# A change to a kernel

A Trainium2 kernel in raw Bass. Each change is traced through the code before it is run; then its result is given, and at the end why.

## The inputs

From the reference program:

~~~python
kernel_name = 'mk_flamingo_gated_d4_seqx_r8_05b618'
~~~

The reference program's inputs, by name, type and shape:

~~~text
x: float32 [8, 128, 128]
ctx_1024: float32 [8, 77, 128]
mask_BxSxS2_ik0: int32 [8, 128, 77]
mask_BxS2_if1: int32 [8, 77]
g_xattn: float32 [4]
g_ffn: float32 [4]
L0_xattn_Wq: float32 [128, 1024]
L0_xattn_Wk: float32 [128, 1024]
L0_xattn_Wv: float32 [128, 1024]
L0_xattn_Wo: float32 [1024, 128]
L0_ffn_w_router: float32 [8, 128]
L0_ffn_w_gate: float32 [256, 128]
L0_ffn_w_down: float32 [8, 128, 256]
L1_xattn_w_kv: float32 [128, 2048]
L1_xattn_w_q: float32 [128, 1024]
L1_xattn_w_out1: float32 [1024, 128]
L1_xattn_w_out2: float32 [128, 128]
L1_xattn_gamma: float32 [128]
L1_ffn_Wg: float32 [128, 8]
L1_ffn_bg: float32 [8]
L1_ffn_W1: float32 [8, 128, 256]
L1_ffn_b1: float32 [8, 256]
L1_ffn_W2: float32 [8, 256, 128]
L1_ffn_b2: float32 [8, 128]
L2_xattn_w_sim: float32 [384]
L2_xattn_b_sim: float32 [1]
L2_xattn_W_qv: float32 [512, 128]
L2_xattn_b_qv: float32 [128]
L2_ffn_gate_w: float32 [8, 128]
L2_ffn_gate_b: float32 [8]
L2_ffn_w1: float32 [8, 128, 512]
L2_ffn_b1: float32 [8, 512]
L2_ffn_w2: float32 [8, 512, 128]
L2_ffn_b2: float32 [8, 128]
L3_xattn_Wq: float32 [128, 128]
L3_xattn_Wk: float32 [128, 128]
L3_xattn_Wv: float32 [128, 128]
L3_xattn_Wo: float32 [128, 128]
L3_ffn_Wr: float32 [128, 8]
L3_ffn_br: float32 [8]
L3_ffn_ln_g: float32 [128]
L3_ffn_ln_b: float32 [128]
L3_ffn_W1: float32 [8, 128, 512]
L3_ffn_b1: float32 [8, 512]
L3_ffn_W2: float32 [8, 512, 128]
L3_ffn_b2: float32 [8, 128]
~~~

## The kernel

This version passes the check below. Parts that the changes do not touch are left out, as marked.

~~~python
from contextlib import ExitStack
import concourse.bass as bass
from concourse import mybir
F32 = mybir.dt.float32
F32R = mybir.dt.float32r
I32 = mybir.dt.int32
ALU = mybir.AluOpType
ACT = mybir.ActivationFunctionType
AX_X = mybir.AxisListType.X
B = 8
S = 128
D = 128
K = 77
H = 16
G = 4
NG = H // G
E = 8
# ... lines 18 to 23 stand in the diff
    def __init__(self, eng, sem):
        self.eng, self.sem, self.n = eng, sem, 0
# ... lines 26 to 35 left out
        self.fills, self.dh, self.scale, self.masked = fills, dh, scale, masked
        self.wide = dh == 64
# ... lines 38 to 51 left out
        for tick in range(NG):
# ... lines 53 to 63 left out
        return None if slot[0] in "XN" else self.BANK[slot[0]][slot[1] % len(self.BANK[slot[0]])]
# ... lines 65 to 67 left out
        base = self.start[bank] + self.first[bank]
        if isinstance(step, int):
            return base + sum(self.bank(s) == bank and self.there(s, e) for e in range(step) for s in self.slots)
        one = self.before(bank, 1)
        return (step - 1) * self.each[bank] + one
    def use(self, kind, n, b):
        slot = next(s for s in self.slots if s[:2] == (kind, n))
        step, bank = b + slot[2], self.bank(slot)
        if isinstance(step, int) and step < 0:
            return bank, self.start[bank] + sum(self.bank(("F", f)) == bank for f in range(n))
        earlier = [s for s in self.slots[:self.slots.index(slot)] if self.bank(s) == bank and self.there(s, step)]
        return bank, self.before(bank, step) + len(earlier)
# ... lines 80 to 88 left out
SHARED = 0
def build(nc, A, out):
    ctx = ExitStack()
    with ctx:
        def sb(name, shape, dt=F32):
            return ctx.enter_context(nc.sbuf_tensor(name, shape, dt))
        sems = {}
        def sem(name):
            if name not in sems:
                sems[name] = ctx.enter_context(nc.semaphore(name))
            return sems[name]
        P = [ctx.enter_context(nc.psum_tensor(f"bank{i}", [128, 512], F32)) for i in range(8)]
        x = sb("x", [S, B, D])
        xn = sb("xn", [S, B, D])
        xnT = sb("xnT", [D, B, S])
        cx = sb("cx", [K, B, D])
        cxT = sb("cxT", [D, B, K])
        ident = sb("ident", [128, 128])
        ones = sb("ones", [128, 128])
        upper = sb("upper", [128, 128])
        gates = sb("gates", [128, 8])
        tg = sb("tg", [128, 8])
        exponent = sb("exponent", [128, 8])
        stats = [sb(f"stats{i}", [128, B, 6]) for i in range(2)]
        mv = [sb(f"mv{i}", [128, B, 2]) for i in range(2)]
# ... lines 114 to 120 stand in the diff
        for n in ("L1o2", "L3q", "L3k", "L3v"):
# ... lines 122 to 138 left out
        va = [sb(f"va{j}", [K, H * 64]) for j in range(2)]
        va8 = [sb(f"va8{j}", [K, H, 32]) for j in range(2)]
        cb = [sb(f"cb{j}", [D, K]) for j in range(2)]
        k3 = sb("k3", [128, K])
        rope = [sb(f"rope{j}", [128, 2, 4, S]) for j in range(2)]
        sc = sb("sc", [S, NG, G, K])
        pr = sb("pr", [S, NG, G, K])
        pT = [sb(f"pT{g}", [K, G, S]) for g in range(NG)]
        mx = sb("mx", [S, NG, G])
        total = sb("total", [S, NG, G])
        rc = sb("rc", [S, NG, G])
        oT = [sb(f"oT{j}", [128, 8, S]) for j in range(2)]
        zT = sb("zT", [D, S])
# ... lines 152 to 163 stand in the diff
        tokens_high = sb("tokens_high", [D, B, S], F32R)
        tokens_low = sb("tokens_low", [D, B, S], F32R)
        w1_high = [sb(f"w1_high{j}", [D, 512], F32R) for j in range(2)]
        w1_low = [sb(f"w1_low{j}", [D, 512], F32R) for j in range(2)]
        lng = sb("lng", [D, 2])
        small = {n: sb(f"r_{n}", [128, B, E]) for n in
# ... lines 170 to 175 stand in the diff
        attended_context = qT[1]
# ... lines 177 to 186 left out
        filled = [sem(f"filled{i}") for i in range(8)]
        taken = [sem(f"taken{i}") for i in range(8)]
        uses, count, attn, ffn = {}, [0] * 8, {}, {}
        def plan_use(key, bank):
            uses[key] = (bank, count[bank])
            count[bank] += 1
        for b in range(B):
            plan_use(("cx", b), b)
        for n in range(4):
# ... lines 196 to 209 left out
            else:
                attn[n] = Attention(PROJECTIONS[n], 8 if n == 3 else 64, 8.0 ** -0.5 if n == 3 else 64.0 ** -0.5,
                                    n != 1, n == 1, SPREAD[n], count)
# ... lines 213 to 222 stand in the diff
                plan_use(("combT", n, 0), 6)
# ... lines 224 to 240 left out
        def out_use(n, i, q):
            after_b2 = isinstance(i, int) and n != SHARED
            return 4 + q % 2, 2 * i + (ffn[n][4 + q % 2] + q // 2 + after_b2)
        def fill(pe, use):
            if positive(use[1]):
                pe.wait_ge(taken[use[0]], use[1])
            return P[use[0]]
        def read(eng, use):
            eng.wait_ge(filled[use[0]], use[1] + 1)
            return P[use[0]]
        def after(eng, use):
            eng.wait_ge(taken[use[0]], use[1] + 1)
        block = ctx.enter_context(nc.Block())
        loads = {}
        def loaded(eng, group):
            eng.wait_ge(sem("ld_" + group), loads[group])
# ... lines 257 to 261 left out
        def want(group, dst, src):
            plan.append((group, dst, src))
            loads[group] = loads.get(group, 0) + 16
        for c_ in range(2):
# ... lines 266 to 297 left out
        for i in range(G):
            want("w3", w["L3o"][32 * i:32 * i + 8, :].rearrange("d (g n) -> d g n", g=NG),
                 A["L3_xattn_Wo"].rearrange("(g i d) n -> i d g n", g=NG, i=G)[i])
# ... lines 301 to 309 stand in the diff
        late_plan = [(w["L1q"][:, :], A["L1_xattn_w_q"]),
# ... lines 311 to 316 left out
        def _(sp):
            for group, dst, src in plan:
# ... lines 319 to 325 stand in the diff
                            if name == "w1":
                                sp.wait_ge(sem(f"w1_split{n}"), 2 * i + (j - 1))
                            elif name == "b1":
                                after(sp, hidden_use(n, i - 1, 2 * j + 1, HIDDEN_BLOCKS[n] - 1))
                            else:
                                sp.wait_ge(filled[5], 2 * i + (ffn[n][5] + j - 1))
# ... lines 332 to 342 stand in the diff
            return int(st in ("y1", "i3"))
        def norm_begin(v, c, st, lo, hi, src):
            o = own(st)
            for t in range(lo, hi):
                last = v.bn_stats(stats[o][:, t, :], src[:, t, :])
            c(last)
            for t in range(lo, hi):
                last = v.bn_aggr(mv[o][:, t, :], stats[o][:, t, :])
            c(last)
            v.tensor_scalar(ve[o][:, lo:hi], mv[o][:, lo:hi, 1], EPS, None, ALU.add).then_inc(sem(f"var_{st}"), hi - lo)
# ... lines 353 to 366 left out
        def norm_half(v, c, st, c_, src, dst):
            norm_begin(v, c, st, 4 * c_, 4 * c_ + 4, src)
            norm_end(v, st, 4 * c_, 4 * c_ + 4, src, dst)
# ... lines 370 to 384 left out
        def between_vector(v, c, n, place):
            norms = between_stages(n)
# ... lines 387 to 392 stand in the diff
                        c(v.scalar_tensor_tensor(yb[:, t, :], yb[:, t, :], mv[1][:, t, 0:1], gamma[:, :], ALU.subtract, ALU.mult))
# ... lines 394 to 421 stand in the diff
# ... lines 422 to 429 left out
        def turn_tensor(pe, st, c_, src):
            use = uses["turn", st, c_]
            bank = fill(pe, use)
            for t in range(4):
                pe.wait_ge(sem(f"out_{st}"), 4 * c_ + t + 1)
                last = nc.tensor.transpose(bank[:, t * S:(t + 1) * S], src[:, 4 * c_ + t, :], ident[:, :])
            last.then_inc(filled[use[0]], 1)
        def turn_scalar(a, st, c_, dst):
# ... lines 438 to 466 stand in the diff
            def step(s, parity):
# ... lines 468 to 488 left out
        def mha_tensor(pe, n):
# ... lines 490 to 528 left out
            def work(kind, g, b, j):
                if kind not in "XN":
# ... lines 531 to 558 left out
                    elif kind == "T":
                        pe.wait_ge(sem(f"weights{n}"), NG * b + (g + 1))
                        for i in range(G):
# ... lines 562 to 571 stand in the diff
                            last = nc.tensor.matmul(bank[32 * i:32 * i + 32, 0:S], va8[j][:, G * g + i, :], pT[g][:, i, :],
# ... lines 573 to 583 left out
                    last.then_inc(filled[use[0]], 1)
            def extra(s, tick):
                if (s, tick) == (1, NG - 1):
                    after(pe, uses["turn", f"a{n}", 1])
# ... lines 588 to 594 stand in the diff
                loaded(pe, "late")
# ... lines 596 to 604 left out
        def mha_vector(v, c, n):
# ... lines 606 to 641 left out
            def work(kind, g, b, j):
# ... lines 643 to 678 left out
                elif kind != "X":
                    use = m.use(kind, g, b)
                    if kind == "Y":
                        bank = read(v, use)
# ... lines 683 to 695 stand in the diff
                    c(v.tensor_scalar(bias0[:, :, :], maskI[:, :, :], 0, NEG, ALU.is_equal, ALU.mult))
                    v.wait_ge(sem("tg"), 1)
# ... lines 698 to 701 left out
        def mha_scalar(a, n):
# ... lines 703 to 724 left out
            def work(kind, g, b, j):
# ... lines 726 to 737 left out
                elif kind != "N":
                    use = m.use(kind, g, b)
                    if kind == "T":
                        bank = read(a, use)
                        nc.scalar.activation(pT[g][:, :, :], bank[0:K, :].rearrange("p (h t) -> p h t", h=G), ACT.Copy)\
# ... lines 743 to 753 stand in the diff
                    if kind == "Z":
                        bank = read(a, use)
                        nc.scalar.activation(zT[:, :], bank[:, 0:S], ACT.Relu).then_inc(taken[use[0]], 1)
# ... lines 757 to 923 left out
        def ffn_loop(eng, unit, biases=None):
# ... lines 925 to 931 left out
        def ffn_tensor(pe, n):
            blocks = HIDDEN_BLOCKS[n]
            width = 128 * blocks
            def hidden(i, q):
                j, c_ = part(i, q)
                if n != SHARED and (j, q) in ((0, 0), (1, 1), (1, 2)):
                    pe.wait_ge(sem(f"w1_split{n}"), 2 * i + (j + 1))
                if n != SHARED and isinstance(i, int) and i == 0:
                    pe.wait_ge(sem(f"tokens_split{n}"), 1)
                for nb in range(blocks):
                    use = hidden_use(n, i, q, nb)
                    bank = fill(pe, use)
                    block, half = slice(nb * 128, (nb + 1) * 128), slice(4 * c_, 4 * c_ + 4)
                    if n == SHARED:
                        last = nc.tensor.matmul(bank[:, :], wg[:, block], xnT[:, half, :], start=True, stop=True)
                    else:
                        nc.tensor.matmul(bank[:, :], w1_high[j][:, block], tokens_high[:, half, :], start=True, stop=False)
                        nc.tensor.matmul(bank[:, :], w1_high[j][:, block], tokens_low[:, half, :], start=False, stop=False)
                        last = nc.tensor.matmul(bank[:, :], w1_low[j][:, block], tokens_high[:, half, :], start=False, stop=True)
                    last.then_inc(filled[use[0]], 1)
            def outputs(i, q):
                j, c_ = part(i, q)
                h = hT[c_ if n == SHARED else q % 2]
                offset = 0 if n == SHARED else width
                if (j, q) in ((0, 0), (1, 1), (1, 2)):
                    pe.wait_ge(sem(f"ld_w2_{n}{j}"), 16 * i + 16)
                use = out_use(n, i, q)
                bank = fill(pe, use)
                for t in range(4):
                    for nb in range(blocks):
                        if n == SHARED:
                            if t == 0:
                                after(pe, hidden_use(n, 0, c_, nb))
                        elif t == 0:
                            after(pe, hidden_use(n, i, q, nb))
                        last = nc.tensor.matmul(bank[:, t * D:(t + 1) * D], h[:, nb, t * S:(t + 1) * S],
                                                we[n][j][:, offset + nb * D:offset + (nb + 1) * D],
                                                start=nb == 0, stop=nb == blocks - 1)
                last.then_inc(filled[use[0]], 1)
# ... lines 971 to 977 left out
            if n == 2:
                turn_first_half(pe, n)
# ... lines 980 to 989 stand in the diff
            if n == SHARED:
                hidden(0, 1)
                pe.wait_ge(sem("chosen"), 1)
# ... lines 993 to 1001 left out
            def biases():
# ... lines 1003 to 1005 left out
                        pe.wait_ge(sem("combined"), n + 1)
                    for t in range(4):
                        last = nc.tensor.transpose(bank[0:E, t * S:(t + 1) * S], small["cb"][:, 4 * c_ + t, :], ident[:, :])
                    last.then_inc(filled[6 + c_], 1)
                for c_ in range(2):
# ... lines 1011 to 1015 left out
                    last.then_inc(filled[4 + c_], 1)
# ... lines 1017 to 1023 stand in the diff
                    bank = read(a, use)
                    if n == SHARED:
                        nc.scalar.activation(hT[q % 2][:, nb, :], bank[:, :], func).then_inc(taken[use[0]], 1)
                    else:
                        j, at = part(i, q)[0], 2 * 128 * blocks + nb
                        if nb == 0 and (j, q) in ((0, 0), (1, 1), (1, 2)):
                            a.wait_ge(sem(f"ld_b1_{n}{j}"), 16 * i + 16)
                        nc.scalar.activation(hT[q % 2][:, nb, :], bank[:, :], func, bias=we[n][j][:, at:at + 1])\
                          .then_inc(taken[use[0]], 1)
            def unit(i, q):
                if q < 3:
                    hidden(i, q + 1)
                elif not isinstance(i, int):
# ... lines 1037 to 1045 stand in the diff
            else:
                def biases():
# ... lines 1048 to 1052 left out
        def ffn_vector(v, c, n):
            s3 = small
            def wide(tile):
                return tile[:, :].unsqueeze(2).to_broadcast([128, B, E])
            def first_largest(values, largest, chosen):
                c(v.tensor_tensor(s3["eq"][:, :, :], values[:, :, :], wide(largest), ALU.is_equal))
                c(v.tensor_tensor(s3["eq"][:, :, :], s3["eq"][:, :, :], s3["pri"][:, :, :], ALU.mult))
                c(v.tensor_reduce(col["km"][:, :], s3["eq"][:, :, :], AX_X, ALU.max))
                c(v.tensor_tensor(chosen[:, :, :], s3["eq"][:, :, :], wide(col["km"]), ALU.is_equal))
# ... lines 1062 to 1065 left out
                v.tensor_copy(s3["L"][:, :, :], logits).then_inc(taken[6], 1)
            else:
                v.tensor_tensor(s3["L"][:, :, :], logits, br[n][:, :].unsqueeze(1).to_broadcast([128, B, E]), ALU.add)\
                 .then_inc(taken[6], 1)
            after(v, use)
            c(v.tensor_reduce(col["m1"][:, :], s3["L"][:, :, :], AX_X, ALU.max))
# ... lines 1072 to 1084 stand in the diff
                v.tensor_tensor(s3["m"][:, :, :], s3["one1"][:, :, :], s3["one2"][:, :, :], ALU.add).then_inc(sem("chosen"), 1)
                v.wait_ge(sem("chosen"), n + 1)
                if n == SHARED:
                    c(v.tensor_tensor(s3["ex"][:, :, :], s3["ex"][:, :, :], wide(col["rz"]), ALU.mult))
                c(v.tensor_tensor(s3["ex"][:, :, :], s3["ex"][:, :, :], s3["m"][:, :, :], ALU.mult))
# ... lines 1090 to 1092 left out
                    v.scalar_tensor_tensor(s3["ex"][:, :, :], rank, CAPACITY + 0.5, s3["ex"][:, :, :], ALU.is_lt, ALU.mult)\
# ... lines 1094 to 1099 left out
                c(v.tensor_scalar(col["km"][:, :], col["km"][:, :], tg[:, 4 + n:5 + n], None, ALU.mult))
                v.tensor_tensor(s3["cb"][:, :, :], s3["ex"][:, :, :], wide(col["km"]), ALU.mult).then_inc(sem("combined"), 1)
            v.wait_ge(sem("combined"), n + 1)
            def unit(i, q):
# ... lines 1104 to 1113 left out
                for t in range(4):
                    tile = 4 * c_ + t
                    last = v.scalar_tensor_tensor(x[:, tile, :], bank[:, t * D:(t + 1) * D],
                                                  s3["cb"][:, tile, bass.ds(2 * i + j, 1)], x[:, tile, :], ALU.mult, ALU.add)
# ... lines 1118 to 1125 stand in the diff
                    bank = read(v, use)
                    v.wait_ge(taken[use[0]], use[1])
                    xs = x[:, 4 * c_:4 * c_ + 4, :]
                    v.tensor_tensor(xs, xs, bank[:, :].rearrange("p (t d) -> p t d", t=4), ALU.add).then_inc(taken[4 + c_], 1)
                if n == 1:
                    loaded(v, "w2")
                    v.tensor_scalar(c3[:, :, :], cxT[:, :, :], wsim[:, 2:3], wsim[:, 0:1], ALU.mult, ALU.add).then_inc(sem("c3"), 1)
                    v.tensor_scalar(c2[:, :, :], cxT[:, :, :], wsim[:, 1:2], None, ALU.mult).then_inc(sem("c3"), 1)
                if n == 2:
                    loaded(v, "w3")
# ... lines 1136 to 1141 stand in the diff
            g.memset(ident[:, :], 0.0).then_inc(sem("identity"), 1)
            g.memset(exponent[:, :], -0.5).then_inc(sem("identity"), 1)
            g.wait_ge(sem("identity"), 2)
            g.affine_select(out=ident[:, :], in_=ident[:, :], compare_op=ALU.not_equal, fill=1.0, base=0,
                            pattern=[[-1, 128]], channel_multiplier=1).then_inc(sem("identity"), 1)
# ... lines 1147 to 1169 left out
            g.affine_select(out=headmask[:, :], in_=headmask[:, :], compare_op=ALU.is_ge, fill=0.0, base=7,
                            pattern=[[8, H]], channel_multiplier=-1).then_inc(done, 1)
            g.wait_ge(done, 10 + E)
            g.wait_ge(sem("cleared"), 3)
# ... lines 1174 to 1191 stand in the diff
        CONSTANTS = 10 + E
        @block.tensor
        def _(pe):
# ... lines 1195 to 1199 left out
            for n in range(4):
                turn_tensor(pe, f"a{n}", 0, xn)
                if n == 2:
# ... lines 1203 to 1209 stand in the diff
            nc.scalar.activation(tg[:, :], gates[:, :], ACT.Tanh).then_inc(sem("tg"), 1)
# ... lines 1211 to 1213 left out
            for n in range(4):
# ... lines 1215 to 1220 left out
                if n == 0:
                    after(a, attn[0].use("Y", 0, B - 1))
                    for dst, src in late_plan:
# ... lines 1224 to 1231 stand in the diff
            for c_ in range(2):
# ... lines 1233 to 1235 left out
            for n in range(4):
# ... lines 1237 to 1239 left out
                if n == 2:
# ... lines 1241 to 1247 stand in the diff
    from concourse.bass_utils import run_bass_kernel_spmd as _run
# ... lines 1249 to 1283 left out
~~~

## The check

Each version is built for the chip and then run in the instruction-level simulator with its race detector on. The run must end, and the outputs must be finite and agree with the reference within bounds. A version can fail by a data race, a semaphore race, a deadlock, NaN or inf, wrong values, a read of memory that it has not written, or a refusal by the build. The simulator fills memory that was never written with NaN and refuses most reads of bytes that still belong to an earlier tile.

## Change 1, to the kernel above

~~~diff
--- before.py
+++ after.py
@@ -18,6 +18,11 @@
 HALF = 4 * S
 UNITS = 2 * E
 CAPACITY = 160
+TILES = B * S // 128 + E - 1
+REGION = B * S
+ROWS = E * REGION + 128
+CARGO = 2 * D + 2
+NOWHERE = 1.0e6
 NEG = -1.0e30
 EPS = 1e-5
 class Chain:
@@ -114,7 +119,10 @@
         ve = [sb(f"ve{i}", [128, B]) for i in range(2)]
         rstd = [sb(f"rstd{i}", [128, B]) for i in range(2)]
         w = {}
-        for n in ("L0q", "L0qs", "L0k", "L0ks", "L0v", "L0o"):
+        wide_weights = sb("wide_weights", [D, 4, H * 64])
+        for i, n in enumerate(("L0q", "L0k", "L0v", "L0o")):
+            w[n] = wide_weights[:, i, :]
+        for n in ("L0qs", "L0ks"):
             w[n] = sb(n, [D, H * 64])
         for n in "qkvo":
             w["L1" + n] = w["L0" + n]
@@ -152,12 +160,12 @@
         yb = sb("yb", [S, B, D])
         wr = {n: sb(f"wr{n}", [D, E]) for n in range(4)}
         br = {n: sb(f"br{n}", [128, E]) for n in (1, 2, 3)}
-        b2 = {n: sb(f"b2{n}", [E, D]) for n in (1, 2, 3)}
+        b2 = {n: sb(f"b2{n}", [E, D]) for n in (1, 2)}
         wg = sb("wg", [D, 2 * 128])
         row = {n: 2 * 128 * HIDDEN_BLOCKS[n] + HIDDEN_BLOCKS[n] if n else 2 * D for n in range(4)}
-        we = {n: [sb(f"we{n}{j}", [128, row[n]]) for j in range(2)] for n in range(4)}
+        we = {n: [sb(f"we{n}{j}", [128, row[n]]) for j in range(2)] for n in range(3)}
         EXPERT_PARTS = {0: {"w2": slice(0, row[0])}}
-        for n in (1, 2, 3):
+        for n in (1, 2):
             m = 128 * HIDDEN_BLOCKS[n]
             EXPERT_PARTS[n] = {"w1": slice(0, m), "b1": slice(2 * m, 2 * m + HIDDEN_BLOCKS[n]), "w2": slice(m, 2 * m)}
         hT = [sb(f"hT{j}", [128, 4, HALF]) for j in range(2)]
@@ -170,6 +178,28 @@
                  ("L", "L2", "ex", "eq", "one1", "one2", "pri", "cb", "m")}
         col = {n: sb(f"c_{n}", [128, B]) for n in ("m1", "m2", "z", "rz", "km", "s")}
         combT = sb("combT", [E, B, S])
+        cargo = sb("cargo", [S, B, CARGO])
+        arrived = cargo[:, :, D:2 * D]
+        counted = {n: sb(f"n_{n}", [128] + shape) for n, shape in
+                   (("base", [1, E]), ("thr", [E, 8]), ("tri", [E, E]), ("slot", [TILES, E]))}
+        integers = sb("integers", [128, TILES, E], I32)
+        route3 = {n: sb(f"t_{n}", [128] + shape) for n, shape in
+                  (("sum", [1, E]), ("over", [E, 8]), ("tiles", [E]), ("before", [E, E]), ("upto", [E]), ("past", [TILES, E]),
+                   ("cut", [TILES, E]), ("expert", [TILES]), ("gone", [TILES]), ("row", [TILES]), ("pos", [B, E]))}
+        position = sb("position", [128, B], I32)
+        table = sb("table", [128, 2 * TILES], I32)
+        far = sb("far", [128, ROWS // 128])
+        tile_b1 = sb("tile_b1", [128, 4, 4])
+        tile_row = sb("tile_row", [128, TILES], I32)
+        tile_w1 = [hT[0][:, k, :] for k in range(4)]
+        tile_hidden = [hT[1][:, k, :].rearrange("p (n t) -> p n t", n=4) for k in range(2)]
+        tile_in = [rope[0][:, :, :, :].rearrange("p a n t -> p (a n t)")[:, CARGO * k:CARGO * (k + 1)] for k in range(3)]
+        tile_xT = [rope[1][:, 0, k, :] for k in range(2)]
+        tile_sum = [rope[1][:, 0, 2 + k, :] for k in range(2)]
+        tile_out = [rope[1][:, 1, k, :] for k in range(3)]
+        tile_w2 = wide_weights[:, :, :].rearrange("p a (b f) -> p (a b) f", b=2)
+        tile_b2 = w["L0qs"][:, :].rearrange("p (e d) -> p e d", e=E)
+        sent = nc.dram_tensor("sent", (ROWS, CARGO), F32, kind="Internal").ap()
         c3 = sc[:, 0:2, :, :].rearrange("p a b k -> p (a b) k")
         c2 = sc[:, 2:4, :, :].rearrange("p a b k -> p (a b) k")
         aT = pT
@@ -213,10 +243,16 @@
                 count[:] = attn[n].end()
             for c_ in range(2):
                 plan_use(("turn", f"f{n}", c_), 6 + c_)
-            plan_use(("logits", n), 6)
             if n == 3:
                 for c_ in range(2):
-                    plan_use(("turn", "i3", c_), 4 + c_)
+                    plan_use(("logits", n, c_), 4 + c_)
+                    plan_use(("rank", n, c_), 6 + c_)
+                for i in range(TILES):
+                    plan_use(("tile_in", i), i % 2)
+                    plan_use(("tile_hidden", i), 2 + i % 2)
+                    plan_use(("tile_out", i), 4 + i % 2)
+                continue
+            plan_use(("logits", n), 6)
             if n == SHARED:
                 plan_use("rank", 7)
             else:
@@ -301,9 +337,8 @@
         want("w3", validI[:, :, :], A["mask_BxS2_if1"].rearrange("(a b) k -> a b k", a=1).to_broadcast([128, B, K]))
         want("f3", wr[3][:, :], A["L3_ffn_Wr"])
         want("f3", br[3][:, :], all_rows(A["L3_ffn_br"], E))
-        want("f3", b2[3][:, :], A["L3_ffn_b2"])
         want("f3", lng[:, :], A["L3_ffn_ln"])
-        for n in (1, 2, 3):
+        for n in (1, 2):
             for j in range(2):
                 for name, columns in EXPERT_PARTS[n].items():
                     want(f"{name}_{n}{j}", we[n][j][:, columns], A[f"L{n}_experts"][j][:, columns])
@@ -319,7 +354,16 @@
                 if group == "w3":
                     sp.wait_ge(sem("cleared"), 3)
                 sp.dma_start(dst, src).then_inc(sem("ld_" + group), 16)
-            for n in range(4):
+            for n in range(3):
+                if n == 1:
+                    sp.wait_ge(sem("far"), 1)
+                    sp.dma_start(sent.rearrange("(p j) c -> p j c", p=128)[:, :, CARGO - 1:CARGO], far[:, :].unsqueeze(2),
+                                 allow_slow_non_contiguous=True).then_inc(sem("unsent"), 16)
+                if n == 2:
+                    after(sp, attn[1].use("Y", 0, B - 1))
+                    sp.dma_start(tile_w2, A["L3_experts"][:, :, 512:1024].rearrange("e p f -> p e f")).then_inc(sem("ld_tile_w2"), 16)
+                    sp.dma_start(tile_b2, A["L3_ffn_b2"].rearrange("(a e) d -> a e d", a=1).to_broadcast([128, E, D]))\
+                      .then_inc(sem("ld_tile_b2"), 16)
                 with sp.Fori(1, E // 2) as i:
                     for j in range(2):
                         for name, columns in EXPERT_PARTS[n].items():
@@ -332,11 +376,30 @@
                             sp.dma_start(we[n][j][:, columns],
                                          A[f"L{n}_experts"][bass.ds(2 * i + j, 1), :, columns].rearrange("a p f -> (a p) f"))\
                               .then_inc(sem(f"ld_{name}_{n}{j}"), 16)
-            for c_ in range(2):
-                after(sp, out_use(3, E // 2 - 1, 2 * c_ + 1))
-                sp.dma_start(out[4 * c_:4 * c_ + 4].rearrange("b t d -> t b d"), x[:, 4 * c_:4 * c_ + 4, :])\
-                  .then_inc(sem("stored"), 16)
-            sp.wait_ge(sem("stored"), 32)
+            sp.wait_ge(sem("table"), 1)
+            expert = [sp.value_load(table[0:1, TILES + i:TILES + i + 1], min_val=0, max_val=E - 1) for i in range(TILES)]
+            start = [sp.value_load(table[0:1, i:i + 1], min_val=0, max_val=ROWS - 128) for i in range(TILES)]
+            def fetch_weights(i):
+                if i >= 4:
+                    after(sp, uses["tile_hidden", i - 4])
+                source = A["L3_experts"][bass.ds(expert[i], 1), :, :].rearrange("a p f -> (a p) f")
+                sp.dma_start(tile_w1[i % 4], source[:, 0:512]).then_inc(sem(f"ld_tile_w1{i % 4}"), 16)
+                sp.dma_start(tile_b1[:, i % 4, :], source[:, 1024:1028]).then_inc(sem(f"ld_tile_w1{i % 4}"), 16)
+            def fetch_tokens(i):
+                if i >= 3:
+                    sp.wait_ge(sem("tile_done"), i - 2)
+                sp.dma_start(tile_in[i % 3], sent[bass.ds(start[i], 128), :]).then_inc(sem(f"ld_tile_in{i % 3}"), 16)
+            for i in range(4):
+                fetch_weights(i)
+            sp.wait_ge(sem("sent"), 16 * B)
+            for i in range(3):
+                fetch_tokens(i)
+            for i in range(3, TILES):
+                if i + 1 < TILES:
+                    fetch_weights(i + 1)
+                fetch_tokens(i)
+            for k in range(3):
+                sp.wait_ge(sem(f"stored{k}"), 16 * ((TILES - k + 2) // 3))
         def one(tile, b):
             return tile[:, bass.ds(b, 1), :].rearrange("p a n -> p (a n)")
         def own(st):
@@ -387,6 +450,8 @@
             for where, stage, t in between_order(n):
                 if where != place:
                     continue
+                if n == 3 and (stage, t) == (1, B - 1):
+                    locate(v, c, 0)
                 if stage:
                     st = norms[stage - 1]
                     if st == "y1":
@@ -394,28 +459,27 @@
                         v.wait_ge(sem("rstd_y1"), t + 1)
                         c(v.scalar_tensor_tensor(x[:, t, :], yb[:, t, :], rstd[1][:, t:t + 1], x[:, t, :], ALU.mult, ALU.add))
                     else:
-                        src, dst = (xn, yb) if st == "i3" else (x, xn)
+                        src, dst = (xn, cargo[:, :, 0:D]) if st == "i3" else (arrived if n == 3 else x, xn)
                         norm_end(v, st, t, t + 1, src, dst)
                 if stage < len(norms):
                     st = norms[stage]
                     if st == "i3":
                         v.wait_ge(sem("out_f3"), t + 1)
-                    norm_begin(v, c, st, t, t + 1, {"y1": yb, "i3": xn}.get(st, x))
+                    norm_begin(v, c, st, t, t + 1, {"y1": yb, "i3": xn, "f3": arrived}.get(st, x))
         def between_pool(g, n):
             norms = between_stages(n)
             for _, stage, t in between_order(n):
-                if n != SHARED and (stage, t) == (0, B - 1):
+                if n in (1, 2) and (stage, t) == (0, B - 1):
                     split_tokens(g, n, 0)
                 if stage < len(norms):
                     norm_root(g, norms[stage], t, t + 1)
-            if n != SHARED:
+            if n in (1, 2):
                 split_tokens(g, n, 1)
         def split_tokens(g, n, c_):
-            src = attended_context if n == 3 else xnT
             g.wait_ge(*rooted[-1])
-            after(g, uses["turn", "i3" if n == 3 else f"f{n}", c_])
+            after(g, uses["turn", f"f{n}", c_])
             half = slice(4 * c_, 4 * c_ + 4)
-            g.tensor_tensor(tokens_low[:, half, :], src[:, half, :], tokens_high[:, half, :], ALU.subtract)\
+            g.tensor_tensor(tokens_low[:, half, :], xnT[:, half, :], tokens_high[:, half, :], ALU.subtract)\
              .then_inc(sem(f"tokens_split{n}"), 1)
         def split_expert(g, n, i, j):
             width = 128 * HIDDEN_BLOCKS[n]
@@ -438,29 +502,22 @@
             use = uses["turn", st, c_]
             bank = read(a, use)
             tiles = bank[:, :].rearrange("p (t s) -> p t s", t=4)
-            for to in (dst,) + ((tokens_high,) if st in ("f1", "f2", "i3") else ()):
-                to = to[:, 4 * c_:4 * c_ + 4, :]
-                if st == "i3":
-                    last = nc.scalar.activation(to, tiles, ACT.Identity, bias=lng[:, 1:2], scale=lng[:, 0:1])
-                else:
-                    last = nc.scalar.activation(to, tiles, ACT.Copy)
+            for to in (dst,) + ((tokens_high,) if st in ("f1", "f2") else ()):
+                last = nc.scalar.activation(to[:, 4 * c_:4 * c_ + 4, :], tiles, ACT.Copy)
             last.then_inc(taken[use[0]], 1)
         def turn_first_half(pe, n):
             turn_tensor(pe, f"f{n}", 0, xn)
-            if n == 3:
-                turn_tensor(pe, "i3", 0, yb)
         def take_first_half(a, n):
             turn_scalar(a, f"f{n}", 0, xnT)
-            if n == 3:
-                loaded(a, "f3")
-                turn_scalar(a, "i3", 0, attended_context)
         def route_half(pe, n, c_):
+            use = uses["logits", n, c_] if n == 3 else uses["logits", n]
             if c_ == 0:
                 loaded(pe, f"f{n}")
-                fill(pe, uses["logits", n])
+            if c_ == 0 or n == 3:
+                fill(pe, use)
             after(pe, uses["turn", f"f{n}", c_])
             for t in range(4 * c_, 4 * c_ + 4):
-                last = nc.tensor.matmul(P[uses["logits", n][0]][:, t * E:(t + 1) * E], xnT[:, t, :], wr[n][:, :],
+                last = nc.tensor.matmul(P[use[0]][:, t * E:(t + 1) * E], xnT[:, t, :], wr[n][:, :],
                                         start=True, stop=True)
             return last
         def rounds(eng, m, project, work, begun=lambda: None, extra=lambda step, tick: None):
@@ -562,10 +619,11 @@
                             last = nc.tensor.transpose(bank[0:K, i * S:(i + 1) * S], pr[:, g, i, :], ident[:, :])
                     elif kind == "A" and m.wide:
                         after(pe, m.use("T", g, b))
-                        for i in range(2):
-                            h = G * g + 2 * i
-                            last = nc.tensor.matmul(bank[:, 2 * i * S:2 * (i + 1) * S], va[j][:, h * 64:(h + 2) * 64],
-                                                    pT[g][:, 2 * i:2 * i + 2, :], start=True, stop=True)
+                        for i in range(G):
+                            h = G * g + i
+                            p_ = slice(64 * (i % 2), 64 * (i % 2) + 64)
+                            last = nc.tensor.matmul(bank[p_, i // 2 * S:(i // 2 + 1) * S], va[j][:, h * 64:(h + 1) * 64],
+                                                    pT[g][:, i, :], start=True, stop=True)
                     elif kind == "A":
                         after(pe, m.use("T", g, b))
                         for i in range(G):
@@ -588,7 +646,9 @@
                 if (s, tick) == (B, 1):
                     turn_first_half(pe, n)
                 if (s, tick) == (B, 2):
-                    route_half(pe, n, 0)
+                    last = route_half(pe, n, 0)
+                    if n == 3:
+                        last.then_inc(filled[uses["logits", n, 0][0]], 1)
             if n:
                 loaded(pe, f"w{n}")
             if n == 1:
@@ -683,13 +743,15 @@
                         if n == 1:
                             v.tensor_copy(one(yb, b), bank[:, 0:D]).then_inc(taken[use[0]], 1)
                         else:
-                            v.scalar_tensor_tensor(one(x, b), bank[:, 0:D], tg[:, n:n + 1], one(x, b), ALU.mult, ALU.add)\
-                             .then_inc(taken[use[0]], 1)
+                            v.scalar_tensor_tensor(one(arrived if n == 3 else x, b), bank[:, 0:D], tg[:, n:n + 1], one(x, b),
+                                                   ALU.mult, ALU.add).then_inc(taken[use[0]], 1)
             def extra(s, tick):
                 for place, stage, t in between_order(n):
                     if place == (s, tick) and stage == 0:
                         after(v, m.use("Y", 0, t))
                 between_vector(v, c, n, (s, tick))
+                if n == 3 and (s, tick) == (B, 2):
+                    choose(v, c, 0)
             def begun():
                 if n == 0:
                     loaded(v, "mask")
@@ -743,11 +805,9 @@
                           .then_inc(taken[use[0]], 1)
                     if kind == "A" and m.wide:
                         bank = read(a, use)
-                        for e in range(2):
-                            p_ = slice(64 * e, 64 * e + 64)
-                            last = nc.scalar.activation(oT[j][p_, 2 * g:2 * g + 2, :],
-                                                        bank[p_, :].rearrange("p (i e t) -> p i e t", i=2, e=2)[:, :, e, :], ACT.Copy)
-                        last.then_inc(taken[use[0]], 1)
+                        nc.scalar.activation(oT[j][:, 2 * g:2 * g + 2, :],
+                                             bank[:, 0:2 * S].rearrange("p (i t) -> p i t", i=2), ACT.Copy)\
+                          .then_inc(taken[use[0]], 1)
                     if kind == "A" and not m.wide:
                         bank = read(a, use)
                         nc.scalar.activation(oT[j][:, g, :], bank[:, 0:S], ACT.Copy).then_inc(taken[use[0]], 1)
@@ -980,10 +1040,6 @@
                 route_half(pe, n, 0)
             turn_tensor(pe, f"f{n}", 1, xn)
             route_half(pe, n, 1).then_inc(filled[uses["logits", n][0]], 1)
-            if n == 3:
-                turn_tensor(pe, "i3", 1, yb)
-                for c_ in range(2):
-                    after(pe, uses["turn", "i3", c_])
             hidden(0, 0)
             if n != SHARED:
                 pe.wait_ge(sem(f"tokens_split{n}"), 2)
@@ -1017,7 +1073,7 @@
             ffn_loop(pe, unit, biases if n != SHARED else None)
         def ffn_scalar(a, n):
             blocks = HIDDEN_BLOCKS[n]
-            func = {0: ACT.Silu, 1: ACT.Relu, 2: ACT.Gelu, 3: ACT.Relu}[n]
+            func = {0: ACT.Silu, 1: ACT.Relu, 2: ACT.Gelu}[n]
             def hidden(i, q):
                 for nb in range(blocks):
                     use = hidden_use(n, i, q, nb)
@@ -1037,9 +1093,6 @@
                     hidden(i + 1, 0)
             a.wait_ge(sem("route_max"), n + 1)
             nc.scalar.activation(small["ex"][:, :, :], small["ex"][:, :, :], ACT.Exp).then_inc(sem("route_exp"), 1)
-            if n == 3:
-                loaded(a, "f3")
-                turn_scalar(a, "i3", 1, attended_context)
             hidden(0, 0)
             if n == SHARED:
                 hidden(0, 1)
@@ -1072,13 +1125,10 @@
             v.tensor_tensor(s3["ex"][:, :, :], s3["L"][:, :, :], wide(col["m1"]), ALU.subtract).then_inc(sem("route_max"), 1)
             first_largest(s3["L"], col["m1"], s3["one1"])
             v.wait_ge(sem("route_exp"), n + 1)
-            if n in (0, 3):
+            if n == SHARED:
                 c(v.tensor_reduce(col["z"][:, :], s3["ex"][:, :, :], AX_X, ALU.add))
                 c(v.reciprocal(col["rz"][:, :], col["z"][:, :]))
-            if n == 3:
-                c(v.tensor_scalar(s3["m"][:, :, :], s3["one1"][:, :, :], tg[:, 7:8], None, ALU.mult))
-                v.tensor_tensor(s3["cb"][:, :, :], s3["m"][:, :, :], wide(col["rz"]), ALU.mult).then_inc(sem("combined"), 1)
-            else:
+            if n < 3:
                 c(v.scalar_tensor_tensor(s3["L2"][:, :, :], s3["one1"][:, :, :], -3.0e38, s3["L"][:, :, :], ALU.mult, ALU.add))
                 c(v.tensor_reduce(col["m2"][:, :], s3["L2"][:, :, :], AX_X, ALU.max))
                 first_largest(s3["L2"], col["m2"], s3["one2"])
@@ -1118,8 +1168,7 @@
                 last.then_inc(taken[use[0]], 1)
                 if isinstance(i, int) and q % 2:
                     after(v, use)
-                    if n < 3:
-                        norm_half(v, c, f"a{n + 1}", c_, x, xn)
+                    norm_half(v, c, f"a{n + 1}", c_, x, xn)
             def biases():
                 for c_ in range(2):
                     use = uses["b2", n, c_]
@@ -1136,6 +1185,200 @@
                     c(v.tensor_scalar(bias3[:, :, :], validI[:, :, :], 0, NEG, ALU.is_equal, ALU.mult))
                     c(v.tensor_tensor(bias3[:, :, :], bias3[:, :, :], causal[:, :].unsqueeze(1).to_broadcast([S, B, K]), ALU.min))
             ffn_loop(v, unit, biases if n != SHARED else None)
+        def lane(tile, i):
+            return tile[:, i:i + 1]
+        def choose(v, c, h):
+            half = slice(4 * h, 4 * h + 4)
+            parts = {n: small[n][:, half, :] for n in ("L", "ex", "eq", "one1", "pri")}
+            columns = {n: col[n][:, half] for n in ("m1", "km")}
+            def wide(name):
+                return columns[name].unsqueeze(2).to_broadcast([128, 4, E])
+            if h == 0:
+                loaded(v, "f3")
+            use = uses["logits", 3, h]
+            logits = read(v, use)[:, 4 * E * h:4 * E * (h + 1)].rearrange("p (t e) -> p t e", t=4)
+            v.tensor_tensor(parts["L"], logits, br[3][:, :].unsqueeze(1).to_broadcast([128, 4, E]), ALU.add)\
+             .then_inc(taken[use[0]], 1)
+            after(v, use)
+            c(v.tensor_reduce(columns["m1"], parts["L"], AX_X, ALU.max))
+            v.tensor_tensor(parts["ex"], parts["L"], wide("m1"), ALU.subtract).then_inc(sem("route_max"), 1)
+            c(v.tensor_tensor(parts["eq"], parts["L"], wide("m1"), ALU.is_equal))
+            c(v.tensor_tensor(parts["eq"], parts["eq"], parts["pri"], ALU.mult))
+            c(v.tensor_reduce(columns["km"], parts["eq"], AX_X, ALU.max))
+            v.tensor_tensor(parts["one1"], parts["eq"], wide("km"), ALU.is_equal).then_inc(sem("chosen3"), 1)
+            v.wait_ge(sem("chosen3"), h + 1)
+            if h == 0:
+                v.tensor_reduce(route3["sum"][:, 0, :], parts["one1"].rearrange("p t e -> p e t"), AX_X, ALU.add)\
+                 .then_inc(sem("summed"), 1)
+        def locate(v, c, h):
+            half = slice(4 * h, 4 * h + 4)
+            z, rz = col["z"][:, half], col["rz"][:, half]
+            v.wait_ge(sem("route_exp"), 4 + h)
+            c(v.tensor_reduce(z, small["ex"][:, half, :], AX_X, ALU.add))
+            c(v.reciprocal(rz, z))
+            v.tensor_scalar(cargo[:, half, 2 * D], rz, tg[:, 7:8], None, ALU.mult).then_inc(sem("gated"), 1)
+            rank = read(v, uses["rank", 3, h])[:, 0:4 * E].rearrange("p (t e) -> p t e", t=4)
+            pos = route3["pos"][:, half, :]
+            c(v.tensor_tensor(pos, rank, counted["base"][:, :, :].to_broadcast([128, 4, E]), ALU.add))
+            c(v.tensor_tensor(pos, pos, small["one1"][:, half, :], ALU.mult))
+            c(v.tensor_reduce(col["s"][:, half], pos, AX_X, ALU.add))
+            v.tensor_copy(position[:, half], col["s"][:, half]).then_inc(sem("placed"), 1)
+        def list_tiles(v, c):
+            use = uses["rank", 3, 1]
+            r = {n: t[0:1] for n, t in route3.items()}
+            k = {n: t[0:1] for n, t in counted.items()}
+            total = read(v, use)[0:1, 4 * E:5 * E]
+            c(v.tensor_tensor(r["over"], total.unsqueeze(2).to_broadcast([1, E, 8]), k["thr"], ALU.is_gt))
+            c(v.tensor_reduce(r["tiles"], r["over"], AX_X, ALU.add))
+            c(v.tensor_tensor(r["before"], r["tiles"].unsqueeze(1).to_broadcast([1, E, E]), k["tri"], ALU.mult))
+            c(v.tensor_reduce(r["upto"], r["before"], AX_X, ALU.add))
+            c(v.tensor_tensor(r["past"], r["upto"].unsqueeze(1).to_broadcast([1, TILES, E]), k["slot"], ALU.is_le))
+            c(v.tensor_tensor(r["cut"], r["past"], r["tiles"].unsqueeze(1).to_broadcast([1, TILES, E]), ALU.mult))
+            c(v.tensor_reduce(r["expert"], r["past"], AX_X, ALU.add))
+            c(v.tensor_reduce(r["gone"], r["cut"], AX_X, ALU.add))
+            c(v.tensor_scalar(table[0:1, TILES:2 * TILES], r["expert"], float(E - 1), None, ALU.min))
+            c(v.scalar_tensor_tensor(r["row"], r["expert"], float(REGION // 128), r["gone"], ALU.mult, ALU.subtract))
+            c(v.tensor_tensor(r["row"], r["row"], k["slot"][:, :, 0], ALU.add))
+            v.tensor_scalar(table[0:1, 0:TILES], r["row"], float(E * REGION // 128), 128.0, ALU.min, ALU.mult)\
+             .then_inc(sem("table"), 1)
+        def rank_half(pe, h):
+            use = uses["rank", 3, h]
+            bank = fill(pe, use)
+            pe.wait_ge(sem("chosen3"), h + 1)
+            chosen = small["one1"]
+            if h == 0:
+                nc.tensor.matmul(bank[:, 0:4 * E], upper[:, :], chosen[:, 0:4, :], start=True, stop=False)
+            else:
+                pe.wait_ge(sem("summed"), 1)
+                nc.tensor.matmul(bank[:, 0:5 * E], ones[:, :], route3["sum"][:, :, :].to_broadcast([128, 5, E]),
+                                 start=True, stop=False)
+                nc.tensor.matmul(bank[:, 0:4 * E], upper[:, :], chosen[:, 4:8, :], start=False, stop=False, skip_group_check=True)
+            most = 3 + h
+            for t in range(most):
+                last = nc.tensor.matmul(bank[:, (t + 1) * E:(4 + h) * E], ones[:, :],
+                                        chosen[:, 4 * h + t:4 * h + t + 1, :].to_broadcast([128, most - t, E]),
+                                        start=False, stop=t == most - 1, skip_group_check=t < most - 1)
+            last.then_inc(filled[use[0]], 1)
+        def sparse_tensor(pe):
+            rank_half(pe, 0)
+            turn_tensor(pe, "f3", 1, xn)
+            route_half(pe, 3, 1).then_inc(filled[uses["logits", 3, 1][0]], 1)
+            rank_half(pe, 1)
+            pe.wait_ge(sem("table"), 1)
+            expert = [pe.value_load(table[0:1, TILES + i:TILES + i + 1], min_val=0, max_val=E - 1) for i in range(TILES)]
+            def turn(i):
+                use = uses["tile_in", i]
+                bank = fill(pe, use)
+                pe.wait_ge(sem(f"ld_tile_in{i % 3}"), 16 * (i // 3 + 1))
+                nc.tensor.transpose(bank[:, 0:128], tile_in[i % 3][:, 0:D], ident[:, :]).then_inc(filled[use[0]], 1)
+            def hidden(i):
+                use = uses["tile_hidden", i]
+                bank = fill(pe, use)
+                pe.wait_ge(sem(f"ld_tile_w1{i % 4}"), 32 * (i // 4 + 1))
+                after(pe, uses["tile_in", i])
+                for nb in range(4):
+                    last = nc.tensor.matmul(bank[:, nb * 128:(nb + 1) * 128], tile_w1[i % 4][:, nb * 128:(nb + 1) * 128],
+                                            tile_xT[i % 2], start=True, stop=True)
+                last.then_inc(filled[use[0]], 1)
+            def outputs(i):
+                use = uses["tile_out", i]
+                bank = fill(pe, use)
+                after(pe, uses["tile_hidden", i])
+                for nb in range(4):
+                    block = tile_w2[:, bass.ds(expert[i], 1), nb * D:(nb + 1) * D].rearrange("p a d -> p (a d)")
+                    last = nc.tensor.matmul(bank[:, 0:D], tile_hidden[i % 2][:, nb, :], block, start=nb == 0, stop=nb == 3)
+                last.then_inc(filled[use[0]], 1)
+            pe.wait_ge(sem("ld_tile_w2"), 16)
+            turn(0)
+            turn(1)
+            hidden(0)
+            for i in range(TILES):
+                if i + 2 < TILES:
+                    turn(i + 2)
+                if i + 1 < TILES:
+                    hidden(i + 1)
+                outputs(i)
+        def sparse_scalar(a):
+            for h in range(2):
+                half = small["ex"][:, 4 * h:4 * h + 4, :]
+                if h:
+                    turn_scalar(a, "f3", 1, xnT)
+                a.wait_ge(sem("route_max"), 4 + h)
+                nc.scalar.activation(half, half, ACT.Exp).then_inc(sem("route_exp"), 1)
+            def turn(i):
+                use = uses["tile_in", i]
+                bank = read(a, use)
+                nc.scalar.activation(tile_xT[i % 2], bank[:, 0:128], ACT.Identity, bias=lng[:, 1:2], scale=lng[:, 0:1])\
+                  .then_inc(taken[use[0]], 1)
+            def hidden(i):
+                use = uses["tile_hidden", i]
+                bank = read(a, use)
+                if i >= 2:
+                    read(a, uses["tile_out", i - 2])
+                for nb in range(4):
+                    last = nc.scalar.activation(tile_hidden[i % 2][:, nb, :], bank[:, nb * 128:(nb + 1) * 128], ACT.Relu,
+                                                bias=tile_b1[:, i % 4, nb:nb + 1])
+                last.then_inc(taken[use[0]], 1)
+            loaded(a, "f3")
+            turn(0)
+            turn(1)
+            for i in range(TILES):
+                hidden(i)
+                if i + 2 < TILES:
+                    turn(i + 2)
+        def sparse_vector(v, c):
+            choose(v, c, 1)
+            locate(v, c, 1)
+            list_tiles(v, c)
+            expert = [v.value_load(table[0:1, TILES + i:TILES + i + 1], min_val=0, max_val=E - 1) for i in range(TILES)]
+            v.wait_ge(sem("ld_tile_b2"), 16)
+            for i in range(TILES):
+                use = uses["tile_out", i]
+                tokens = tile_in[i % 3]
+                v.wait_ge(sem(f"ld_tile_in{i % 3}"), 16 * (i // 3 + 1))
+                v.tensor_copy(tile_row[:, i:i + 1], tokens[:, CARGO - 1:CARGO])
+                bank = read(v, use)
+                biases = tile_b2[:, bass.ds(expert[i], 1), :].rearrange("p a d -> p (a d)")
+                v.tensor_tensor(tile_sum[i % 2], bank[:, 0:D], biases, ALU.add).then_inc(taken[use[0]], 1)
+                after(v, use)
+                if i >= 3:
+                    v.wait_ge(sem(f"stored{i % 3}"), 16 * (i // 3))
+                v.scalar_tensor_tensor(tile_out[i % 3], tile_sum[i % 2], tokens[:, 2 * D:2 * D + 1], tokens[:, D:2 * D],
+                                       ALU.mult, ALU.add).then_inc(sem("tile_done"), 1)
+        def sparse_pool(g):
+            flat = out.rearrange("b t d -> (b t) d")
+            g.wait_ge(sem("unsent"), 16)
+            for h in range(2):
+                g.wait_ge(sem("placed"), h + 1)
+                g.wait_ge(sem("gated"), h + 1)
+                g.wait_ge(sem("out_i3"), 4 * h + 4)
+                for t in range(4 * h, 4 * h + 4):
+                    g.indirect_dma_start(out=sent, out_offset=bass.IndirectOffsetOnAxis(ap=position[:, t:t + 1], axis=0),
+                                         in_=cargo[:, t, :], in_offset=None).then_inc(sem("sent"), 16)
+            for i in range(TILES):
+                g.wait_ge(sem("tile_done"), i + 1)
+                g.indirect_dma_start(out=flat, out_offset=bass.IndirectOffsetOnAxis(ap=tile_row[:, i:i + 1], axis=0),
+                                     in_=tile_out[i % 3], in_offset=None, bounds_check=B * S - 1, oob_is_err=False)\
+                 .then_inc(sem(f"stored{i % 3}"), 16)
+        def sparse_constants(g):
+            g.memset(far[:, :], NOWHERE).then_inc(sem("far"), 1)
+            step = sem("integers")
+            n = 0
+            for name, pattern, base, spread in (("rows", [[128, B]], 0, 1), ("base", [[0, 1], [REGION, E]], -1, 0),
+                                                ("thr", [[0, E], [128, 8]], 0, 0), ("tri", [[1, E], [-1, E]], 0, 0),
+                                                ("slot", [[1, TILES], [0, E]], 0, 0)):
+                if name == "rows":
+                    ints, floats = integers[:, 0, 0:B], cargo[:, :, CARGO - 1]
+                else:
+                    ints, floats = integers[:, 0:pattern[0][1], :], counted[name][:, :, :]
+                g.iota(ints, pattern=pattern, base=base, channel_multiplier=spread).then_inc(step, 1)
+                g.wait_ge(step, n + 1)
+                if name == "tri":
+                    g.tensor_scalar(floats, ints, 0, None, ALU.is_ge).then_inc(step, 1)
+                else:
+                    g.tensor_copy(floats, ints).then_inc(step, 1)
+                n += 2
+                g.wait_ge(step, n)
         @block.gpsimd
         def _(g):
             done = sem("constants")
@@ -1174,18 +1417,22 @@
             for n in range(4):
                 for c_ in range(2 if n else 0):
                     norm_root(g, f"a{n}", 4 * c_, 4 * c_ + 4)
+                if n == 1:
+                    sparse_constants(g)
                 if n != 2:
                     mha_pool(g, n)
                 elif n == 2:
                     g.wait_ge(*rooted[-1])
-                if n != SHARED:
+                if n in (1, 2):
                     if n == 1:
                         g.wait_ge(*rooted[-1])
                     for j in range(2):
                         split_expert(g, n, 0, j)
                         g.wait_ge(sem(f"w1_split{n}"), j + 1)
                 between_pool(g, n)
-                if n != SHARED:
+                if n == 3:
+                    sparse_pool(g)
+                elif n != SHARED:
                     with g.Fori(1, E // 2) as i:
                         for j in range(2):
                             split_expert(g, n, i, j)
@@ -1203,7 +1450,10 @@
                     coat_tensor(pe)
                 else:
                     mha_tensor(pe, n)
-                ffn_tensor(pe, n)
+                if n == 3:
+                    sparse_tensor(pe)
+                else:
+                    ffn_tensor(pe, n)
         @block.scalar
         def _(a):
             loaded(a, "gates")
@@ -1224,8 +1474,11 @@
                         nc.scalar.dma_start(dst, src).then_inc(sem("ld_late"), 16)
                 if n == 2:
                     take_first_half(a, n)
-                turn_scalar(a, f"f{n}", 1, xnT)
-                ffn_scalar(a, n)
+                if n == 3:
+                    sparse_scalar(a)
+                else:
+                    turn_scalar(a, f"f{n}", 1, xnT)
+                    ffn_scalar(a, n)
         @block.vector
         def _(v):
             c = Chain(v, sem("vector"))
@@ -1241,7 +1494,10 @@
                     coat_vector(v, c)
                 else:
                     mha_vector(v, c, n)
-                ffn_vector(v, c, n)
+                if n == 3:
+                    sparse_vector(v, c)
+                else:
+                    ffn_vector(v, c, n)
 def kernel(**inputs):
     import numpy as _np
     import concourse.bacc as _bacc
~~~

### Trace

1. The hunks in order.
- Constants: TILES=15, REGION=1024, ROWS=8320, CARGO=258.
- wide_weights holds L0q/k/v/o; `b2[3]` and `we[3]` go.
- New cargo, counted, route3, table; aliases of rope, hT, wide_weights and L0qs; DRAM `sent`.
- Plan for n==3: logits on banks 4/5, rank on 6/7, tiles on 0..5.
- SP: preload of `far`, tile_w2, tile_b2, then the tile loop.
- Norms go through arrived and cargo; i3 turns and splits removed.
- Wide A writes partition halves; its ScalarE copy becomes one instruction.
- Y of n==3 writes arrived; choose/locate run inside layer 3.
- `ffn_*` lose their n==3 branches; `sparse_*` for four engines; dispatch.

2. Does the A change keep head order? Old: head G*g+2i+e landed in oT half e, slot 2g+i. New: i=0..3 goes to partitions 64*(i%2), columns (i//2)*S; the copy puts columns 0:2S in slots 2g, 2g+1. Head 3 goes to the upper half, slot 2g+1, as before. The halves are different quadrants, so each `start=True` clears only its own bits. Same layout.

3. Can logits on bank 4 at (B,2) overtake an attention use? The removed `turn_tensor(pe, "i3", 0, yb)` used bank 4 at (B,1), one tick earlier, with a use number planned after attention. So bank 4 is free by then.

4. Routing waits. route_max stands at 3 after layers 0..2; choose(0) makes it 4 and ScalarE waits for 4+0; the second half waits for 5. locate(0) waits route_exp>=4 and rank 0. rank_half(0) is PE's first instruction group after attention and needs chosen3>=1, given by choose(0) at (B,2). It precedes the turn of f3 half 1, which needs the norm after locate(0). No cycle appears; the exact tick of between_order is in left-out lines.

5. Rank sums. h=0: upper over slots 0..3, then ones with t=0,1,2 into columns (t+1)*8:32, widths 24, 16, 8. h=1: ones times sum opens 0:40, upper adds 0:32, then t=0..3 add 8:40, 16:40, 24:40, 32:40. Slot 4 thus holds the total. The opening matmul clears the bank's bits once and covers every later column, so all others accumulate. Ranks count from 1 if upper includes the diagonal, as `CAPACITY + 0.5` indicates; base 1024e-1 makes them zero-based.

6. Table. thr is 0,128..896, so `is_gt` counts ceil(total/128). tri (e>=e') gives inclusive sums. Row = 8*expert+slot-gone. For spare slots expert=8, row>=64, clipped to 64*128=8192=ROWS-128, in bounds; expert is clipped to 7. Sum of ceilings is at most 15=TILES. Correct.

7. Does VectorE load experts before they land? `expert = [v.value_load(table[0:1, TILES + i...` has no wait on "table". The expert half, however, is written by `c(v.tensor_scalar(table[0:1, TILES:2 * TILES]...` and chained; only the row half carries the later increment, and VectorE does not load that half. PE and SP wait for "table". Closed.

8. Who writes cargo? Columns 0:128 by the i3 norm (out_i3), 128:256 by Y, consumed by norm f3 before out_i3, 256 by locate (gated), 257 by GpSimd itself, with its step waited. The scatter waits for placed, gated, out_i3 and unsent. SP waits for sent>=128=16*8, the full count of all eight. Destination rows are unique.

9. Tile loop, i=0, 3, 14. fetch_weights(4) waits taken of hidden 0, past both PE's w1 read and ScalarE's b1 read. fetch_tokens(3) waits tile_done 1, after turn 0 and VectorE's last use of tile_in[0]. w1 semaphores count 32 per use for two DMAs, and the waits ask the full 32*(i//4+1). tile_xT[0] is rewritten by turn(2) after ScalarE saw hidden 0 filled. tile_hidden[0] is rewritten at i=2 after tile_out 0 filled. tile_out[0] is rewritten at i=3 after stored0>=16. At i=14 SP fetches into tile_in[2] after tile_done 12. Final waits are 16*5 for each k. tile_row's copy precedes tile_done on the same in-order engine.

10. Aliases. tile_in needs 774 of rope's 1024 columns. tile_w2 is 8x512 over 4x1024, loaded after layer 1's last Y; tile_b2 is 8x128 over L0qs. hT[0] and hT[1] are taken after table, downstream of FFN 2 through x. Layer 2's weights are in lines not printed; nothing printed gives it L0's.

11. Which bytes of `sent` are read unwritten? Only column 257 of all rows is preset; partial tiles and row 8192 onward bring NaN into tile_in. Does NaN reach a real token? The turn is PE's transpose mode, not an ordinary product; the Trainium skill's TensorE page describes it as a MATMUL with `transpose_mode` on but does not say how NaN travels. If data is moved, NaN stays in its token's column. The hidden matmul has tokens as moving columns, outputs has tokens as output rows, the final add is per partition. Unsent rows carry 1e6, above 1023, so `bounds_check` with `oob_is_err=False` drops them. `tile_row` reads only the preset column. An identity product instead would spread NaN to the whole tile; a strict check of unwritten DRAM would also object.

12. Space: about 12.5 KB added against 8.7 KB removed per partition; the total cannot be formed. SP holds 30 loaded values, a register demand no printed line limits. GpSimd touches no PSUM in the new code; indirect DMAs are issued from it, as required.

13. Weighing: ordering, counts and indices close. The riskiest access is the fetch of partly unwritten `sent` rows, closed by the preset column 257 and the bounds-checked scatter, provided NaN on discarded rows is tolerated. The forecast leans to a pass, with NaN or an unwritten read as the main alternative.

Verdict before the run: it passes the check (chance of passing: 60 in 100).

### Result

The version produced NaN or inf.

~~~text
NonfiniteError: sent has 25700 nan elements, 77.82218992248062%
~~~

## Trying a fix

Step 11 found it: only column 257 of `sent` is preset. A `fetch_tokens` read holds 128 * 258 = 33024 elements; 100 unsent rows leave 100 * 257 = 25700 NaN, the reported 77.82 percent. Presetting whole rows covers partial and spare tiles alike.

~~~diff
--- before.py
+++ after.py
@@ -185,9 +185,11 @@
         integers = sb("integers", [128, TILES, E], I32)
         route3 = {n: sb(f"t_{n}", [128] + shape) for n, shape in
-                  (("sum", [1, E]), ("over", [E, 8]), ("tiles", [E]), ("before", [E, E]), ("upto", [E]), ("past", [TILES, E]),
-                   ("cut", [TILES, E]), ("expert", [TILES]), ("gone", [TILES]), ("row", [TILES]), ("pos", [B, E]))}
+                  (("sum", [1, E]), ("over", [E, 8]), ("tiles", [E]), ("before", [E, E]), ("upto", [E]),
+                   ("expert", [TILES]), ("gone", [TILES]), ("row", [TILES]), ("pos", [B, E]))}
         position = sb("position", [128, B], I32)
         table = sb("table", [128, 2 * TILES], I32)
-        far = sb("far", [128, ROWS // 128])
+        far = sb("far", [128, CARGO])
+        route3["past"] = far[:, 0:TILES * E].rearrange("p (i e) -> p i e", e=E)
+        route3["cut"] = far[:, TILES * E:2 * TILES * E].rearrange("p (i e) -> p i e", e=E)
         tile_b1 = sb("tile_b1", [128, 4, 4])
         tile_row = sb("tile_row", [128, TILES], I32)
@@ -357,7 +359,7 @@
             for n in range(3):
                 if n == 1:
-                    sp.wait_ge(sem("far"), 1)
-                    sp.dma_start(sent.rearrange("(p j) c -> p j c", p=128)[:, :, CARGO - 1:CARGO], far[:, :].unsqueeze(2),
-                                 allow_slow_non_contiguous=True).then_inc(sem("unsent"), 16)
+                    sp.wait_ge(sem("far"), 2)
+                    sp.dma_start(sent.rearrange("(p j) c -> p j c", p=128),
+                                 far[:, :].unsqueeze(1).to_broadcast([128, ROWS // 128, CARGO])).then_inc(sem("unsent"), 16)
                 if n == 2:
                     after(sp, attn[1].use("Y", 0, B - 1))
@@ -1226,4 +1228,5 @@
         def list_tiles(v, c):
             use = uses["rank", 3, 1]
+            v.wait_ge(sem("unsent"), 16)
             r = {n: t[0:1] for n, t in route3.items()}
             k = {n: t[0:1] for n, t in counted.items()}
@@ -1362,5 +1365,6 @@
                  .then_inc(sem(f"stored{i % 3}"), 16)
         def sparse_constants(g):
-            g.memset(far[:, :], NOWHERE).then_inc(sem("far"), 1)
+            g.memset(far[:, 0:CARGO - 1], 0.0).then_inc(sem("far"), 1)
+            g.memset(far[:, CARGO - 1:CARGO], NOWHERE).then_inc(sem("far"), 1)
             step = sem("integers")
             n = 0
~~~

All 8320 rows start as 257 zeros and NOWHERE, so every fetch is finite and unsent rows are still dropped. `far` grows to 258 words, but `past` and `cut` now lie inside it, so space shrinks by 47 words per partition; the `unsent` wait guards that reuse. The broadcast source in the DMA and a later fault in the tile loop remain as risks, smaller than the chance of a pass. Chance of passing: 77 in 100.

The patched version passed the check.

The run confirms that whole-row presets make the `fetch_tokens` reads finite; the patched version was not run on a chip. The patch cures the fault and keeps the sparse routing. The preset DMA now writes all 258 columns. Placing `past` and `cut` inside `far` only saves space, and for it VectorE gains a wait on `unsent` in `list_tiles`. No run tested that reuse or its wait alone.

## Why change 1 failed

The deciding rule comes from the section on the check: memory never written holds NaN. The run shows that the check objects at the source `sent`, before `bounds_check` can drop a row. Before the change these lines had no such exposure: layer 3 had no DRAM scratch buffer and took its tokens from on-chip tiles.

On a chip the harm is unclear: the bounds check drops the unsent rows, and whether a stale NaN would stay in its own column through a PE transpose is not settled by anything printed.

The trace in hindsight. Step 11 found the exact place, "Only column 257 of all rows is preset", and added that "a strict check of unwritten DRAM would also object". It gave its main effort to whether NaN could reach a real token, which does not decide a check that fails at the read. Step 13 then made the pass depend on "provided NaN on discarded rows is tolerated", an assumption that no printed line supports. The full-width slice `sent[bass.ds(start[i], 128), :]` beside the one-column preset showed the failure: any expert whose count is above zero and not a multiple of 128 gives a partly unwritten fetch, and a spare tile gives one too. The patched version presets both kinds.

Step 2 has a false reason: "each `start=True` clears only its own bits" does not hold within one half. Heads `i` = 0 and 2 share a bank and partitions 0 to 63, and heads 1 and 3 share partitions 64 to 127. By the Trainium skill's PSUM page, a first matmul clears the bits of the whole bank on the quadrants it writes, so the later head also clears the earlier head's bits. This is harmless here, because the data stay and each head is one complete matmul with nothing added later.

To carry over. When a change routes rows through a DRAM scratch buffer and reads them back in fixed 128-row blocks, compare the columns and rows preset or scattered with the full block read; discarding padding rows later does not satisfy a check that rejects NaN at the read.
